# Adjacency-streaming phase: double-buffered node-feature pairs normalised in place, ReLU moved to the transpose copy, and one shared reciprocal-root chain per pair

A Trainium2 kernel in raw Bass, reviewed for correctness before it was run.

## The reference

~~~python
import numpy as np
import jax
import jax.numpy as jnp
def _softmax(x, axis=-1):
    return jax.nn.softmax(x, axis=axis)
def _gelu(x):
    return jax.nn.gelu(x, approximate=True)
def _silu(x):
    return jax.nn.silu(x)
def _sigmoid(x):
    return jax.nn.sigmoid(x)
def _layernorm(x, axis=-1, eps=1e-05):
    m = jnp.mean(x, axis=axis, keepdims=True)
    v = jnp.var(x, axis=axis, keepdims=True)
    return (x - m) / jnp.sqrt(v + eps)
def _scatter_add(tgt, idx, src, axis=0):
    return tgt.at[idx].add(src)
def _segment_sum(src, seg, n):
    return jax.ops.segment_sum(src, seg, n)
kernel_name = 'mk_adj_preln_d4_adj_r2_2c6823'
def setup_inputs(seed: int=0):
    np.random.seed(seed)
    _w = jnp.asarray
    def _rec_inputs():
        import jax
        import jax.numpy as jnp
        _gk = jax.random.key(seed)
        x = -0.0002928 + 1 * jax.random.normal(jax.random.fold_in(_gk, 1), (4096, 256), jnp.float32)
        _a = jax.random.bernoulli(jax.random.fold_in(_gk, 2), 0.000976562, (4096, 4096))
        _a = jnp.logical_or(_a, jnp.swapaxes(_a, -1, -2))
        _a = jnp.logical_or(_a, jnp.eye(4096, dtype=bool))
        _af = _a.astype(jnp.float32)
        adj = _af
        return (x, adj)
    x, adj = _rec_inputs()
    def _L0_gnn_setup():
        import jax, jax.numpy as jnp
        import numpy as np
        SIZE_U = 2048
        SIZE_V = 2048
        N = SIZE_U + SIZE_V
        C_IN = 256
        C_OUT = 256
        EDGE_P = 0.005
        LEAKY_SLOPE = 0.01
        def _xavier_uniform(key, shape):
            fan_in, fan_out = shape
            lim = float(np.sqrt(6.0 / (fan_in + fan_out)))
            return jax.random.uniform(key, shape, jnp.float32, minval=-lim, maxval=lim)
        key = jax.random.key(seed)
        k1, k2, k3, k4 = jax.random.split(key, 4)
        x = jax.random.normal(k1, (N, C_IN), jnp.float32)
        adj = (jax.random.uniform(k2, (N, N)) < EDGE_P).astype(jnp.float32)
        weightr = _xavier_uniform(k3, (C_IN, C_OUT))
        weightd = _xavier_uniform(k4, (C_IN, C_OUT))
        bias = jnp.zeros((C_OUT,), jnp.float32)
        return {'x': x, 'adj': adj, 'weightr': weightr, 'weightd': weightd, 'bias': bias}
    _L0_gnn_all = _L0_gnn_setup()
    _L0_gnn_in = {k: v for k, v in _L0_gnn_all.items() if k in ('weightr', 'weightd', 'bias')}
    del _L0_gnn_all
    def _L1_gnn_setup():
        import jax, jax.numpy as jnp
        import numpy as np
        EPS = 1e-08
        key = jax.random.key(seed)
        k1, k2, k3, k4 = jax.random.split(key, 4)
        N, IN, OUT = (4096, 256, 256)
        x = jax.random.normal(k1, (N, IN), dtype=jnp.float32)
        adj = jax.random.uniform(k2, (N, N), dtype=jnp.float32)
        W = jax.random.normal(k3, (OUT, IN), dtype=jnp.float32) * (1.0 / np.sqrt(IN))
        b = jax.random.normal(k4, (OUT,), dtype=jnp.float32) * 0.01
        return {'x': x, 'adj': adj, 'W': W, 'b': b}
    _L1_gnn_all = _L1_gnn_setup()
    _L1_gnn_in = {k: v for k, v in _L1_gnn_all.items() if k in ('W', 'b')}
    del _L1_gnn_all
    def _L2_gnn_setup():
        import jax, jax.numpy as jnp
        import numpy as np
        N, NIN, NOUT = (4096, 256, 256)
        key = jax.random.key(seed)
        k1, k2, k3 = jax.random.split(key, 3)
        H = jax.random.normal(k1, (N, NIN), dtype=jnp.float32)
        adj_matrix = jax.random.uniform(k2, (N, N), dtype=jnp.float32)
        W = jax.random.normal(k3, (NOUT, NIN), dtype=jnp.float32) / np.sqrt(NIN)
        b = jnp.zeros((NOUT,), dtype=jnp.float32)
        return {'H': H, 'adj_matrix': adj_matrix, 'W': W, 'b': b}
    _L2_gnn_all = _L2_gnn_setup()
    _L2_gnn_in = {k: v for k, v in _L2_gnn_all.items() if k in ('W', 'b')}
    del _L2_gnn_all
    def _L3_gnn_setup():
        import jax, jax.numpy as jnp
        import numpy as np
        N = 8192
        D_IN = 256
        D_OUT = 256
        AVG_DEG = 32.0
        key = jax.random.key(seed)
        k1, k2, k3, k4 = jax.random.split(key, 4)
        p = AVG_DEG / N
        adjacency = (jax.random.uniform(k1, (N, N)) < p).astype(jnp.float32)
        adjacency = jnp.maximum(adjacency, adjacency.T)
        node_degree = jnp.sum(adjacency, axis=1, keepdims=True) + 1.0
        x = jax.random.normal(k2, (N, D_IN), dtype=jnp.float32)
        W = jax.random.normal(k3, (D_IN, D_OUT), dtype=jnp.float32) * (1.0 / np.sqrt(D_IN))
        b = jax.random.normal(k4, (D_OUT,), dtype=jnp.float32) * 0.01
        return {'x': x, 'adjacency': adjacency, 'node_degree': node_degree, 'W': W, 'b': b}
    _L3_gnn_all = _L3_gnn_setup()
    _L3_gnn_in = {k: v for k, v in _L3_gnn_all.items() if k in ('W', 'b')}
    del _L3_gnn_all
    return {'x': x, 'adj': adj, 'L0_gnn_weightr': _L0_gnn_in['weightr'], 'L0_gnn_weightd': _L0_gnn_in['weightd'], 'L0_gnn_bias': _L0_gnn_in['bias'], 'L1_gnn_W': _L1_gnn_in['W'], 'L1_gnn_b': _L1_gnn_in['b'], 'L2_gnn_W': _L2_gnn_in['W'], 'L2_gnn_b': _L2_gnn_in['b'], 'L3_gnn_W': _L3_gnn_in['W'], 'L3_gnn_b': _L3_gnn_in['b']}
def reference(x, adj, L0_gnn_weightr, L0_gnn_weightd, L0_gnn_bias, L1_gnn_W, L1_gnn_b, L2_gnn_W, L2_gnn_b, L3_gnn_W, L3_gnn_b):
    import jax
    import jax.numpy as jnp
    def _L0_gnn_ref(x, adj, weightr, weightd, bias):
        import jax, jax.numpy as jnp
        import numpy as np
        SIZE_U = 2048
        SIZE_V = 2048
        N = SIZE_U + SIZE_V
        C_IN = 256
        C_OUT = 256
        EDGE_P = 0.005
        LEAKY_SLOPE = 0.01
        def _xavier_uniform(key, shape):
            fan_in, fan_out = shape
            lim = float(np.sqrt(6.0 / (fan_in + fan_out)))
            return jax.random.uniform(key, shape, jnp.float32, minval=-lim, maxval=lim)
        A = adj + jnp.eye(N, dtype=adj.dtype)
        deg = A.sum(axis=1)
        dinv = jnp.where(deg > 0, jax.lax.rsqrt(deg), 0.0)
        A = A * dinv[:, None] * dinv[None, :]
        R = x[:SIZE_U] @ weightr
        D = x[SIZE_U:] @ weightd
        h = jnp.concatenate([R, D], axis=0)
        out = A @ h + bias
        return jax.nn.leaky_relu(out, negative_slope=LEAKY_SLOPE)
    def _L1_gnn_ref(x, adj, W, b):
        import jax, jax.numpy as jnp
        import numpy as np
        EPS = 1e-08
        deg = adj.sum(axis=1)
        dis = (deg + EPS) ** (-0.5)
        a_norm = dis[:, None] * adj * dis[None, :]
        h = a_norm @ x
        return h @ W.T + b
    def _L2_gnn_ref(H, adj_matrix, W, b):
        import jax, jax.numpy as jnp
        import numpy as np
        N, NIN, NOUT = (4096, 256, 256)
        n = adj_matrix.shape[0]
        A = adj_matrix + jnp.eye(n, dtype=adj_matrix.dtype)
        deg = jnp.sum(A, axis=0)
        d = deg ** (-0.5)
        d = jnp.where(jnp.isinf(d), 0.0, d)
        A = d[:, None] * A * d[None, :]
        Hm = A @ H
        out = jnp.tanh(Hm @ W.T + b)
        return out
    def _L3_gnn_ref(x, adjacency, node_degree, W, b):
        import jax, jax.numpy as jnp
        import numpy as np
        N = 8192
        D_IN = 256
        D_OUT = 256
        AVG_DEG = 32.0
        n = adjacency.shape[0]
        a_hat = adjacency + jnp.eye(n, dtype=adjacency.dtype)
        dinv = jax.lax.rsqrt(node_degree)
        a_norm = dinv * a_hat * dinv
        pooled = a_norm @ x + x
        return jax.nn.relu(pooled @ W + b)
    deg = jnp.maximum((adj != 0).astype(jnp.float32).sum(-1), 1.0)
    h = jnp.maximum(_layernorm(x, axis=-1), 0.0)
    x = x + _L0_gnn_ref(h, adj, L0_gnn_weightr, L0_gnn_weightd, L0_gnn_bias)
    h = jnp.maximum(_layernorm(x, axis=-1), 0.0)
    x = x + _L1_gnn_ref(h, adj, L1_gnn_W, L1_gnn_b)
    h = jnp.maximum(_layernorm(x, axis=-1), 0.0)
    x = x + _L2_gnn_ref(h, adj, L2_gnn_W, L2_gnn_b)
    h = jnp.maximum(_layernorm(x, axis=-1), 0.0)
    x = x + _L3_gnn_ref(h, adj, deg[..., None], L3_gnn_W, L3_gnn_b)
    return x
_drawn_inputs = setup_inputs
def setup_inputs(seed=0):
    import zlib
    import numpy as np
    out = dict(_drawn_inputs(seed))
    spreads = {'L0_gnn_bias': (0.0, 0.1), 'L2_gnn_b': (0.0, 0.1)}
    factors = {'L1_gnn_b': 8.0, 'L3_gnn_b': 8.0}
    for name, (base, spread) in spreads.items():
        noise = np.random.default_rng([zlib.crc32(name.encode()), seed]).standard_normal(out[name].shape)
        drawn = base * np.exp(spread * noise) if base else spread * noise
        out[name] = jnp.asarray(drawn.astype(out[name].dtype))
    for name, factor in factors.items():
        out[name] = (out[name] * factor).astype(out[name].dtype)
    return out
~~~

## The kernel before

This version passed the check below.

~~~python
import concourse.bass as bass
from concourse import mybir
from contextlib import ExitStack
P = 128
N = 4096
C = 256
T = N // P
KT = C // P
CHUNK = 512
CT = CHUNK // P
NCH = N // CHUNK
STREAMED = 3
H_BOUND = C ** 0.5
G_SCALE = 2.0 ** 15 / H_BOUND
LN_EPS = 1e-5
LEAK = 0.01
F32 = mybir.dt.float32
F16 = mybir.dt.float16
F8 = mybir.dt.float8e4
I32 = mybir.dt.int32
ALU = mybir.AluOpType
ACT = mybir.ActivationFunctionType
AX = mybir.AxisListType
def build(nc, x_in, adj, wr, wd, b0, w1t, b1, w2t, b2, w3, b3, out):
    ctx = ExitStack()
    with ctx:
        def sb(name, shape, dt):
            return ctx.enter_context(nc.sbuf_tensor(name, shape, dt))
        def sem(name):
            return ctx.enter_context(nc.semaphore(name))
        x_dram = nc.dram_tensor("x_between_layers", (N, C), F32, kind="Internal").ap()
        g_dram = nc.dram_tensor("g_next", (NCH, P, CT * 2 * C), F16, kind="Internal").ap()
        a8 = sb("a8", [P, T, N], F8)
        g = sb("g", [P, T, 2, C], F16)
        arena = sb("arena", [P, 4 * (N // 2)], F32)
        stage = arena[:, :].rearrange("p (s n) -> p s n", s=4)
        def part(first, words):
            return arena[:, first:first + words]
        CW = CT * C
        pooledT = part(0, 2 * CW).rearrange("p (b k n) -> p b k n", b=2, k=KT)
        x = part(2 * CW, 2 * CW).rearrange("p (b t c) -> p b t c", b=2, t=CT)
        u = part(4 * CW, CW).rearrange("p (t c) -> p t c", t=CT)
        gfull = part(5 * CW, CW).rearrange("p (t c) -> p t c", t=CT)
        g_out = part(6 * CW, CW).bitcast(F16).rearrange("p (t s c) -> p t s c", t=CT, s=2)
        diag = part(7 * CW, CW).bitcast(F16).rearrange("p (b t m n) -> p b t m n", b=2, t=CT, m=2)
        w_proj = sb("w_proj", [P, 4, KT, C], F32)
        y0 = w_proj[:, 0]
        x_pair = w_proj[:, 1]
        w_in = w_proj[:, 2:4]
        bias = sb("bias", [P, 4, C], F32)
        hn = bias[:, 0:2, :]
        hT = bias[:, 2:4, :].rearrange("p a c -> p (a c)").rearrange("p (k b n) -> p k b n", k=KT, b=2)
        ident = sb("ident", [P, P], F32)
        rowsum = sb("rowsum", [P, T, 2], F32)
        deg1 = sb("deg1", [P, T], F32)
        deg = sb("deg", [P, T], F32)
        deg_hi = sb("deg_hi", [P, T], F16)
        deg_hi32 = sb("deg_hi32", [P, T], F32)
        deg_lo32 = sb("deg_lo32", [P, T], F32)
        dinv1 = sb("dinv1", [P, T], F32)
        dinv = sb("dinv", [P, T], F32)
        out_scale = sb("out_scale", [P, 4, T], F32)
        g_scale = sb("g_scale", [P, 4, T], F32)
        wmax_part = sb("wmax_part", [P, 1], F32)
        wmax = sb("wmax", [P, 2], F32)
        stats = sb("stats", [P, CT, 6], F32)
        mv = sb("mv", [P, CT, 2], F32)
        var = sb("var", [P, CT], F32)
        rstd = sb("rstd", [P, CT], F32)
        ln_scale = sb("ln_scale", [P, CT], F32)
        newton_a = sb("newton_a", [P, T], F32)
        newton_b = sb("newton_b", [P, T], F32)
        bank = [ctx.enter_context(nc.psum_tensor(f"bank{k}", [P, CHUNK], F32)) for k in range(8)]
        def acc(ch):
            k = 2 * ((ch + 1) % 2)
            return bank[k], bank[k + 1]
        def acc_streamed(ch):
            return bank[2 * ch], bank[2 * ch + 1]
        def y_of(ch, q):
            return bank[4 + 2 * ((ch + 1) % 2) + q // 2][:, (q % 2) * C:(q % 2 + 1) * C]
        hT_bank, y0_bank = bank[6], bank[7]
        w_in_loaded = sem("w_in_loaded")
        bias_in = sem("bias_in")
        proj_in = sem("proj_in")
        x_pair_in = sem("x_pair_in")
        stage_in = [sem(f"stage_in{s}") for s in range(4)]
        x_in_sb = [sem("x_in_sb0"), sem("x_in_sb1")]
        x_stored = [sem("x_stored0"), sem("x_stored1")]
        g_spilled = sem("g_spilled")
        g_in = [sem(f"g_in{k}") for k in range(NCH)]
        ident_made = sem("ident_made")
        wmax_part_made = sem("wmax_part_made")
        wmax_made = sem("wmax_made")
        diag_added = sem("diag_added")
        a8_made = sem("a8_made")
        streamed = sem("streamed")
        h_made = sem("h_made")
        hT_done = sem("hT_done")
        hT_copied = sem("hT_copied")
        y0_done = sem("y0_done")
        g0_made = sem("g0_made")
        proj_ident_made = sem("proj_ident_made")
        scales_made = sem("scales_made")
        acc_done = sem("acc_done")
        group_used = sem("group_used")
        diag_patched = sem("diag_patched")
        pooled_made = sem("pooled_made")
        y_done = sem("y_done")
        y_read = sem("y_read")
        tanh_in = sem("tanh_in")
        tanh_done = sem("tanh_done")
        gfull_made = sem("gfull_made")
        hi_made = sem("hi_made")
        g_made = sem("g_made")
        x_made = sem("x_made")
        diag_made = sem("diag_made")
        waits_past = sem("waits_past")
        dve_step = sem("dve_step")
        pool_step = sem("pool_step")
        block = ctx.enter_context(nc.Block())
        adj_pairs = adj.rearrange("(i b p) (h n) -> i b p h n", b=2, p=P, h=2)
        x_in_pairs = x_in.rearrange("(i b p) c -> i p b c", p=P, b=2)
        def chunks_of(a):
            return a.rearrange("(n t p) c -> n p t c", p=P, t=CT)
        def wait_past(eng, sem_, value):
            eng.wait_ge(sem_, value)
            if not isinstance(value, int):
                eng.sem_inc(waits_past, 1)
        @block.sync
        def _(sp):
            for k, w in enumerate((wr, wd)):
                sp.dma_start(w_in[:, k], w.rearrange("(k p) n -> p k n", p=P)).then_inc(w_in_loaded, 16)
            sp.dma_start(x_pair, x_in_pairs[0]).then_inc(x_pair_in, 16)
            def load_pair(i, first):
                for s in range(4):
                    if not first:
                        sp.wait_ge(a8_made, i * 4 + (s - 3))
                    sp.dma_start(stage[:, s, :], adj_pairs[i, s // 2, :, s % 2, :]) \
                        .then_inc(stage_in[s], 16)
            def load_x_pair(i):
                sp.wait_ge(h_made, i)
                sp.dma_start(x_pair, x_in_pairs[i]).then_inc(x_pair_in, 16)
            load_pair(0, True)
            load_x_pair(1)
            with nc.sync.Fori(1, T // 2 - 1) as i:
                load_x_pair(i + 1)
                load_pair(i, False)
            load_pair(T // 2 - 1, False)
            sp.wait_ge(a8_made, 2 * T)
            for b in range(2):
                sp.dma_start(x[:, b], chunks_of(x_in)[b]).then_inc(x_in_sb[b], 16)
            sp.wait_ge(y0_done, T // 2)
            for l, b in enumerate((b0, b1, b2, b3)):
                sp.dma_start(bias[:, l, :], b.rearrange("(a c) -> a c", a=1).to_broadcast([P, C])) \
                    .then_inc(bias_in, 16)
            for k, w in enumerate((w1t, w2t, w3)):
                sp.dma_start(w_proj[:, k + 1], w.rearrange("(k p) n -> p k n", p=P)).then_inc(proj_in, 16)
            def after_chunk(layer, ch, b, src, src_ch):
                n = ch + layer * NCH
                sp.wait_ge(x_made, n + 1)
                sp.dma_start(chunks_of(x_dram if layer < 3 else out)[ch], x[:, b]).then_inc(x_stored[b], 16)
                if layer < 3:
                    sp.wait_ge(g_made, n + 1)
                    sp.dma_start(g_dram[ch], g_out.rearrange("p t s c -> p (t s c)")).then_inc(g_spilled, 16)
                if src is not None:
                    sp.wait_ge(x_stored[b], (ch - b) * 8 + (16 + layer * (NCH // 2) * 16))
                    sp.dma_start(x[:, b], chunks_of(src)[src_ch]).then_inc(x_in_sb[b], 16)
            for layer in range(4):
                src = x_in if layer == 0 else x_dram
                with nc.sync.Fori(0, NCH // 2 - 1) as pair:
                    for b in range(2):
                        after_chunk(layer, pair * 2 + b, b, src, pair * 2 + (b + 2))
                for b in range(2):
                    after_chunk(layer, NCH - 2 + b, b, x_dram if layer < 3 else None, b)
            for b in range(2):
                sp.wait_ge(x_stored[b], 16 * 4 * (NCH // 2))
        @block.gpsimd
        def _(pool):
            pool.memset(ident[:, :], 0.0).then_inc(pool_step, 1)
            pool.wait_ge(pool_step, 1)
            pool.affine_select(out=ident[:, :], in_=ident[:, :], compare_op=ALU.not_equal, fill=1.0,
                               base=0, pattern=[[-1, P]], channel_multiplier=1).then_inc(ident_made, 1)
            pool.wait_ge(wmax_part_made, 1)
            pool.partition_all_reduce(wmax[:, 0:1], wmax_part[:, 0:1], P,
                                      bass.bass_isa.ReduceOp.max).then_inc(wmax_made, 1)
            pool.wait_ge(ident_made, 1)
            def add_ident(i, b):
                for h in range(2):
                    pool.wait_ge(stage_in[2 * b + h], i * 16 + 16)
                rows = stage[:, 2 * b:2 * b + 2, :].rearrange("p s n -> p (s n)")
                at = rows[:, bass.ds(i * (2 * P) + b * P, P)]
                pool.tensor_tensor(at, at, ident[:, :], ALU.add).then_inc(diag_added, 1)
            with nc.gpsimd.Fori(0, T // 2) as i:
                for b in range(2):
                    add_ident(i, b)
            def patch_diagonal(layer, ch):
                if layer == 0 and ch < STREAMED:
                    pool.wait_ge(streamed, T)
                else:
                    pool.wait_ge(acc_done, layer * NCH + ch + 1 - STREAMED)
                for j in range(ch * CT, (ch + 1) * CT):
                    at = a8[:, j, j * P:(j + 1) * P]
                    last = pool.tensor_tensor(at, at, ident[:, :], ALU.subtract if layer == 0 else ALU.add,
                                              saturate=False)
                last.then_inc(diag_patched, 1)
            def bring_back(layer, k):
                group = g[:, k * CT:(k + 1) * CT].rearrange("p t s c -> p (t s c)")
                if k < NCH - 1:
                    pool.wait_ge(group_used, layer * (NCH - 1) + k + 1)
                    pool.wait_ge(g_spilled, 16 * (layer * NCH + k + 1))
                    pool.dma_start(group, g_dram[k]).then_inc(g_in[k], 16)
                else:
                    pool.wait_ge(acc_done, (layer + 1) * NCH - STREAMED)
                    pool.wait_ge(g_made, (layer + 1) * NCH)
                    pool.dma_start(group, g_out.rearrange("p t s c -> p (t s c)")).then_inc(g_in[k], 16)
            for layer in range(3):
                if layer < 2:
                    for ch in range(NCH - 1):
                        patch_diagonal(layer, ch)
                for k in range(NCH - 1):
                    bring_back(layer, k)
                if layer < 2:
                    patch_diagonal(layer, NCH - 1)
                bring_back(layer, NCH - 1)
        @block.tensor
        def _(pe):
            def transpose_h(i):
                pe.wait_ge(h_made, i + 1)
                if i >= 1:
                    pe.wait_ge(hT_copied, i)
                for k in range(KT):
                    for b in range(2):
                        last = nc.tensor.transpose(hT_bank[:, (k * 2 + b) * P:(k * 2 + b + 1) * P],
                                                   hn[:, b, k * P:(k + 1) * P], ident[:, :])
                last.then_inc(hT_done, 1)
            def input_product(i):
                pe.wait_ge(hT_copied, i + 1)
                for b in range(2):
                    for k in range(KT):
                        last = nc.tensor.matmul(y0_bank[:, b * C:(b + 1) * C], hT[:, k, b, :],
                                                w_in[:, i // (T // 4), k, :],
                                                start=(k == 0), stop=(k == KT - 1))
                last.then_inc(y0_done, 1)
            def pool_block(banks, ch, j, last_block=True):
                for c in range(KT):
                    for s in range(2):
                        done = nc.tensor.matmul(banks[c][:, :], g[:, j, s, c * P:(c + 1) * P],
                                                a8[:, j, ch * CHUNK:(ch + 1) * CHUNK],
                                                start=(j == 0 and s == 0),
                                                stop=(last_block and j == T - 1 and s == 1))
                return done
            pe.wait_ge(ident_made, 1)
            pe.wait_ge(w_in_loaded, 16 * 2)
            transpose_h(0)
            input_product(0)
            transpose_h(1)
            for i in range(T // 2):
                pe.wait_ge(g0_made, i + 1)
                if i + 1 < T // 2:
                    input_product(i + 1)
                for b in range(2):
                    j = 2 * i + b
                    pe.wait_ge(a8_made, 2 * j + 2)
                    for ch in range(STREAMED):
                        last = pool_block(acc_streamed(ch), ch, j)
                    last.then_inc(streamed, 1)
                    if b == 0 and i + 2 < T // 2:
                        transpose_h(i + 2)
            def pool_chunk(layer, ch, n, before, diagonal):
                if n is not None:
                    wait_past(pe, pooled_made, n * 2 - 2)
                if layer is not None and not diagonal:
                    wait_past(pe, diag_patched, (layer - 1) * NCH + (ch + 1))
                last_of_layer = ch == NCH - 1
                for j in range(T):
                    if layer is not None and j % CT == 0:
                        wait_past(pe, g_in[j // CT], layer * 16)
                    done = pool_block(acc(ch), ch, j, last_block=not diagonal)
                    if last_of_layer and j % CT == CT - 1 and j != T - 1 and not diagonal:
                        done.then_inc(group_used, 1)
                    for at, step in before:
                        if j == at:
                            step()
                if diagonal:
                    for q in range(CT):
                        for c in range(KT):
                            for s in range(2):
                                for m in range(2):
                                    done = nc.tensor.matmul(
                                        acc(ch)[c][:, q * P:(q + 1) * P],
                                        g[:, ch * CT + q, s, c * P:(c + 1) * P], diag[:, ch % 2, q, m, :],
                                        start=False, stop=(q == CT - 1 and s == 1 and m == 1))
                done.then_inc(acc_done, 1)
            def project(ch, n, weights):
                pe.wait_ge(pooled_made, n * 2 + 2)
                pe.wait_ge(y_read, n - 1)
                for q in range(CT):
                    for k in range(KT):
                        done = nc.tensor.matmul(y_of(ch, q), pooledT[:, ch % 2, k, q * P:(q + 1) * P],
                                                weights[:, k, :], start=(k == 0), stop=(k == KT - 1))
                done.then_inc(y_done, 1)
            def untranspose(ch):
                pe.wait_ge(pooled_made, ch * 2 + 2)
                if ch == 1:
                    pe.wait_ge(pooled_made, 2 * STREAMED)
                if ch >= 2:
                    pe.wait_ge(y_read, ch - 1)
                for q in range(CT):
                    for k in range(KT):
                        done = nc.tensor.transpose(y_of(ch, q)[:, k * P:(k + 1) * P],
                                                   pooledT[:, ch % 2, k, q * P:(q + 1) * P], ident[:, :])
                done.then_inc(y_done, 1)
            for ch in range(STREAMED, NCH):
                if ch == STREAMED:
                    pe.wait_ge(pooled_made, 2)
                    before = [(3, lambda: untranspose(0)), (7, lambda: untranspose(1)),
                              (15, lambda: untranspose(2))]
                    pool_chunk(None, ch, None, before, False)
                else:
                    pool_chunk(None, ch, ch, [(3, lambda: untranspose(ch - 1))], False)
            def pool_layer(layer, diagonal):
                for ch in range(NCH):
                    n = layer * NCH + ch
                    w = w_proj[:, layer - 1] if ch == 0 else w_proj[:, layer]
                    before = [(3, lambda: project(ch - 1, n - 1, w))]
                    if diagonal:
                        before.append((T - 1, lambda: pe.wait_ge(diag_made, ch + 1)))
                    pool_chunk(layer, ch, n, before, diagonal)
            pe.wait_ge(proj_in, 16 * 3)
            pe.wait_ge(proj_ident_made, 1)
            with nc.tensor.Fori(1, 3) as layer:
                pool_layer(layer, False)
            pool_layer(3, True)
            project(NCH - 1, 4 * NCH - 1, w_proj[:, 3])
        @block.scalar
        def _(act):
            def convert(j):
                act.wait_ge(diag_added, j + 1)
                for h in range(2):
                    nc.scalar.activation(a8[:, j, h * (N // 2):(h + 1) * (N // 2)],
                                         stage[:, 2 * (j % 2) + h, :], ACT.Copy,
                                         accum_out=rowsum[:, j, h:h + 1], saturate=False) \
                        .then_inc(a8_made, 1)
            def copy_hT(i):
                act.wait_ge(hT_done, i + 1)
                if i > 0:
                    act.wait_ge(y0_done, i)
                nc.scalar.copy(hT.rearrange("p k b n -> p (k b n)"), hT_bank[:, :]).then_inc(hT_copied, 1)
            copy_hT(0)
            for j in range(T):
                convert(j)
                if j % 2 == 0 and j // 2 + 1 < T // 2:
                    copy_hT(j // 2 + 1)
            act.wait_ge(streamed, T)
            act.wait_ge(scales_made, 1)
            for ch in range(STREAMED):
                if ch == 2:
                    act.wait_ge(y_done, 1)
                for c in range(KT):
                    nc.scalar.copy(pooledT[:, ch % 2, c, :], acc_streamed(ch)[c][:, :]).then_inc(pooled_made, 1)
            def copy_pooled(parity, n):
                act.wait_ge(acc_done, n - (STREAMED - 1))
                act.wait_ge(y_done, n - 1)
                for c in range(KT):
                    nc.scalar.copy(pooledT[:, parity, c, :], acc(parity)[c][:, :]).then_inc(pooled_made, 1)
            def g_hi(layer, n):
                if layer == 3:
                    return
                if layer == 2:
                    act.wait_ge(tanh_in, n - (2 * NCH - 1))
                    nc.scalar.activation(u[:, :, :], u[:, :, :], ACT.Tanh).then_inc(tanh_done, 1)
                act.wait_ge(gfull_made, n + 1)
                if layer > 0 or not isinstance(n, int) or n > 0:
                    act.wait_ge(g_spilled, n * 16)
                nc.scalar.activation(g_out[:, :, 0, :], gfull[:, :, :], ACT.Relu).then_inc(hi_made, 1)
            for ch in range(STREAMED + 1):
                if ch == STREAMED:
                    copy_pooled(ch % 2, ch)
                g_hi(0, ch)
            for layer in range(4):
                if 0 < layer < 3:
                    act.wait_ge(g_in[NCH - 1], 16 * layer)
                with nc.scalar.Fori((STREAMED + 1) // 2 if layer == 0 else 0, NCH // 2) as pair:
                    for b in range(2):
                        n = pair * 2 + (layer * NCH + b)
                        copy_pooled(b, n)
                        g_hi(layer, n)
        @block.vector
        def _(dve):
            class Steps:
                def __init__(self):
                    self.base, self.taken = 0, 0
                def after(self, ins, before_norm=False):
                    ins.then_inc(dve_step, 1)
                    self.taken += 1
                    if before_norm:
                        wait_past(dve, dve_step, self.base + self.taken)
                    else:
                        dve.wait_ge(dve_step, self.base + self.taken)
                def loop(self, start, stop, body, per_pass):
                    total = self.base + self.taken
                    with nc.vector.Fori(start, stop) as i:
                        self.base = (i - start) * per_pass + total
                        self.taken = 0
                        body(i)
                        assert self.taken == per_pass, (self.taken, per_pass)
                    self.base = 0
                    self.taken = total + per_pass * (stop - start)
            st = Steps()
            after = st.after
            V = nc.vector
            def rsqrt(dst, src, a, b):
                after(V.tensor_scalar(a.bitcast(I32), src.bitcast(I32), 1, None, ALU.logical_shift_right))
                after(V.tensor_scalar(dst.bitcast(I32), a.bitcast(I32), -1.0, float(0x5f3759df),
                                      ALU.mult, ALU.add))
                for _ in range(3):
                    after(V.tensor_tensor(a, dst, dst, ALU.mult))
                    after(V.scalar_tensor_tensor(b, a, -0.5, src, ALU.mult, ALU.mult))
                    after(V.scalar_tensor_tensor(dst, b, 1.5, dst, ALU.add, ALU.mult))
            RSQRT_STEPS = 11
            def norm_stats(tiles, n):
                for q in range(n):
                    last = V.bn_stats(stats[:, q, :], tiles[:, q, :])
                after(last, before_norm=True)
                for q in range(n):
                    last = V.bn_aggr(mv[:, q, :], stats[:, q, :])
                after(last)
                after(V.tensor_scalar(var[:, 0:n], mv[:, 0:n, 1], LN_EPS, None, ALU.add))
                rsqrt(rstd[:, 0:n], var[:, 0:n], newton_a[:, 0:n], newton_b[:, 0:n])
            NORM_STEPS = 3 + RSQRT_STEPS
            def norm_pair(i, first):
                wait_past(dve, x_pair_in, i * 16 + 16)
                norm_stats(x_pair, 2)
                if not first:
                    dve.wait_ge(hT_done, i)
                for b in range(2):
                    last = V.tensor_scalar(hn[:, b, :], x_pair[:, b, :], mv[:, b, 0:1],
                                           rstd[:, b:b + 1], ALU.subtract, ALU.mult)
                after(last)
                V.tensor_scalar(hn[:, :, :], hn[:, :, :], 0.0, None, ALU.max).then_inc(h_made, 1)
            def g_pair(i):
                dve.wait_ge(a8_made, i * 4 + 4)
                cols = bass.ds(i * 2, 2)
                after(V.tensor_tensor(deg1[:, cols], rowsum[:, cols, 0], rowsum[:, cols, 1], ALU.add))
                rsqrt(dinv1[:, cols], deg1[:, cols], newton_a[:, 0:2], newton_b[:, 0:2])
                after(V.tensor_scalar(g_scale[:, 0, cols], dinv1[:, cols], wmax[:, 1:2], None, ALU.mult))
                dve.wait_ge(y0_done, i + 1)
                for b in range(2):
                    last = V.tensor_scalar(y0[:, b, :], y0_bank[:, b * C:(b + 1) * C],
                                           g_scale[:, 0, bass.ds(i * 2 + b, 1)], None, ALU.mult)
                after(last)
                pair = g[:, cols]
                after(V.tensor_copy(pair[:, :, 0, :], y0[:, :, :]))
                V.tensor_tensor(pair[:, :, 1, :], y0[:, :, :], pair[:, :, 0, :], ALU.subtract) \
                    .then_inc(g0_made, 1)
                dve.wait_ge(g0_made, i + 1)
            dve.wait_ge(w_in_loaded, 16 * 2)
            V.tensor_reduce(wmax_part[:, 0:1], w_in.rearrange("p a k n -> p (a k n)"), AX.X, ALU.max,
                            apply_absolute_value=True).then_inc(wmax_part_made, 1)
            norm_pair(0, True)
            norm_pair(1, False)
            dve.wait_ge(wmax_made, 1)
            after(V.tensor_scalar(wmax[:, 0:1], wmax[:, 0:1], C * 2.0 ** -15, 1e-30, ALU.mult, ALU.max))
            after(V.reciprocal(wmax[:, 1:2], wmax[:, 0:1]))
            def pair_body(i):
                g_pair(i - 1)
                norm_pair(i + 1, False)
            G_STEPS = 1 + RSQRT_STEPS + 3
            st.loop(1, T // 2 - 1, pair_body, G_STEPS + NORM_STEPS + 1)
            g_pair(T // 2 - 2)
            g_pair(T // 2 - 1)
            after(V.tensor_scalar(deg[:, :], deg1[:, :], -1.0, 1.0, ALU.add, ALU.max))
            V.tensor_scalar(out_scale[:, 0, :], dinv1[:, :], wmax[:, 0:1], None, ALU.mult) \
                .then_inc(scales_made, 1)
            rsqrt(dinv[:, :], deg[:, :], newton_a[:, :], newton_b[:, :])
            V.tensor_scalar(out_scale[:, 1, :], dinv[:, :], 1.0 / G_SCALE, None, ALU.mult)
            V.tensor_scalar(out_scale[:, 2, :], dinv1[:, :], 1.0 / G_SCALE, None, ALU.mult)
            after(V.reciprocal(newton_a[:, :], deg[:, :]))
            V.tensor_scalar(out_scale[:, 3, :], newton_a[:, :], 1.0 / G_SCALE, None, ALU.mult)
            V.tensor_scalar(g_scale[:, 1, :], dinv[:, :], G_SCALE, None, ALU.mult)
            V.tensor_scalar(g_scale[:, 2, :], dinv1[:, :], G_SCALE, None, ALU.mult)
            V.memset(g_scale[:, 3, :], G_SCALE)
            after(V.tensor_copy(deg_hi[:, :], deg[:, :]))
            after(V.tensor_copy(deg_hi32[:, :], deg_hi[:, :]))
            after(V.tensor_tensor(deg_lo32[:, :], deg[:, :], deg_hi32[:, :], ALU.subtract))
            after(V.memset(w_proj[:, 0, :, :], 0.0))
            for k in range(KT):
                last = V.tensor_copy(w_proj[:, 0, k, k * P:(k + 1) * P], ident[:, :])
            last.then_inc(proj_ident_made, 1)
            dve.wait_ge(bias_in, 16 * 4)
            def make_diag(ch, parity):
                for q in range(CT):
                    t = ch * CT + q
                    V.tensor_scalar(diag[:, parity, q, 0, :], ident[:, :], deg_hi32[:, bass.ds(t, 1)], None, ALU.mult)
                    last = V.tensor_scalar(diag[:, parity, q, 1, :], ident[:, :], deg_lo32[:, bass.ds(t, 1)],
                                           None, ALU.mult)
                last.then_inc(diag_made, 1)
            def finish(layer, ch, parity):
                n = ch + layer * NCH
                t = ch * CT
                xs = x[:, parity]
                dve.wait_ge(y_done, n + 1)
                for q in range(CT):
                    last = V.scalar_tensor_tensor(u[:, q, :], y_of(parity, q), out_scale[:, layer, bass.ds(t + q, 1)],
                                                  bias[:, layer, :], ALU.mult, ALU.add)
                last.then_inc(y_read, 1)
                dve.wait_ge(y_read, n + 1)
                if layer == 0:
                    after(V.scalar_tensor_tensor(u[:, :, :], u[:, :, :], LEAK, u[:, :, :], ALU.mult, ALU.max))
                elif layer == 2:
                    V.tensor_copy(stats[:, 0, 0:1], u[:, CT - 1, 0:1]).then_inc(tanh_in, 1)
                    dve.wait_ge(tanh_done, ch + 1)
                dve.wait_ge(x_in_sb[parity], (n - parity) * 8 + 16)
                if layer == 3:
                    V.scalar_tensor_tensor(xs, u[:, :, :], 0.0, xs, ALU.max, ALU.add).then_inc(x_made, 1)
                    dve.wait_ge(x_made, n + 1)
                    return
                V.tensor_tensor(xs, u[:, :, :], xs, ALU.add).then_inc(x_made, 1)
                wait_past(dve, x_made, n + 1)
                norm_stats(xs, CT)
                after(V.tensor_tensor(ln_scale[:, :], rstd[:, 0:CT], g_scale[:, layer + 1, bass.ds(t, CT)], ALU.mult))
                for q in range(CT):
                    last = V.tensor_scalar(gfull[:, q, :], xs[:, q, :], mv[:, q, 0:1],
                                           ln_scale[:, q:q + 1], ALU.subtract, ALU.mult)
                last.then_inc(gfull_made, 1)
                dve.wait_ge(gfull_made, n + 1)
                dve.wait_ge(hi_made, n + 1)
                V.scalar_tensor_tensor(g_out[:, :, 1, :], gfull[:, :, :], 0.0, g_out[:, :, 0, :],
                                       ALU.max, ALU.subtract).then_inc(g_made, 1)
                dve.wait_ge(g_made, n + 1)
            for ch in range(STREAMED + 1):
                finish(0, ch, ch % 2)
            finish_steps = [2 + NORM_STEPS, 1 + NORM_STEPS, 1 + NORM_STEPS, 0]
            for layer in range(4):
                def pair_of_chunks(pair):
                    for b in range(2):
                        ch = pair * 2 + b
                        if layer == 3:
                            dve.wait_ge(acc_done, ch + (3 * NCH + 1 - STREAMED))
                        finish(layer, ch, b)
                        if layer == 3:
                            make_diag_ahead(ch, b)
                def make_diag_ahead(ch, b):
                    make_diag(ch + 2, b)
                if layer < 3:
                    st.loop((STREAMED + 1) // 2 if layer == 0 else 0, NCH // 2, pair_of_chunks,
                            2 * finish_steps[layer])
                else:
                    for b in range(2):
                        make_diag(b, b)
                    st.loop(0, NCH // 2 - 1, pair_of_chunks, 0)
                    for b in range(2):
                        finish(3, NCH - 2 + b, b)
_INS = ["x", "adj", "L0_gnn_weightr", "L0_gnn_weightd", "L0_gnn_bias", "L1_gnn_W", "L1_gnn_b",
        "L2_gnn_W", "L2_gnn_b", "L3_gnn_W", "L3_gnn_b"]
def kernel(**inputs):
    import numpy as _np
    import concourse.bacc as _bacc
    from concourse import mybir as _mybir
    from concourse.bass_utils import run_bass_kernel_spmd as _run
    nc = _bacc.Bacc("TRN2", target_bir_lowering=False, num_devices=1)
    arrays, args = {}, []
    for name in _INS:
        a = _np.asarray(inputs[name])
        if name in ("L1_gnn_W", "L2_gnn_W"):
            a = a.T
        a = _np.ascontiguousarray(a)
        arrays[f"in_{name}"] = a
        args.append(nc.dram_tensor(f"in_{name}", a.shape, _mybir.dt.from_np(a.dtype), kind="ExternalInput").ap())
    out = nc.dram_tensor("out", (4096, 256), _mybir.dt.float32, kind="ExternalOutput").ap()
    build(nc, *args, out)
    r = _run(nc, [arrays], core_ids=[0])
    return r.results[0]["out"]
~~~

## The change

The first phase streams the adjacency while it normalises the node features, transposes them and forms the first layer's operand. This version gives the feature pairs two buffers, normalises them in place, and applies ReLU when ScalarE copies the transposes out of PSUM, so the separate normalised buffer goes away. VectorE runs one Newton reciprocal root over four columns, two for the layer norm of pair i and two for the degrees of pair i-2, which shortens its dependent chain. The freed space is regrouped into one six-slot tensor that later holds the projection weights and biases.

~~~diff
--- before.py
+++ after.py
@@ -42,15 +42,15 @@
         u = part(4 * CW, CW).rearrange("p (t c) -> p t c", t=CT)
         gfull = part(5 * CW, CW).rearrange("p (t c) -> p t c", t=CT)
         g_out = part(6 * CW, CW).bitcast(F16).rearrange("p (t s c) -> p t s c", t=CT, s=2)
         diag = part(7 * CW, CW).bitcast(F16).rearrange("p (b t m n) -> p b t m n", b=2, t=CT, m=2)
-        w_proj = sb("w_proj", [P, 4, KT, C], F32)
-        y0 = w_proj[:, 0]
-        x_pair = w_proj[:, 1]
-        w_in = w_proj[:, 2:4]
-        bias = sb("bias", [P, 4, C], F32)
-        hn = bias[:, 0:2, :]
-        hT = bias[:, 2:4, :].rearrange("p a c -> p (a c)").rearrange("p (k b n) -> p k b n", k=KT, b=2)
+        slots = sb("slots", [P, 6, KT, C], F32)
+        y0 = slots[:, 0]
+        x_pairs = slots[:, 1:3]
+        w_in = slots[:, 3:5]
+        hT = slots[:, 5].rearrange("p a c -> p (a c)").rearrange("p (k b n) -> p k b n", k=KT, b=2)
+        w_proj = slots[:, 0:4]
+        bias = slots[:, 4:6].rearrange("p s a c -> p (s a) c")
         ident = sb("ident", [P, P], F32)
         rowsum = sb("rowsum", [P, T, 2], F32)
         deg1 = sb("deg1", [P, T], F32)
         deg = sb("deg", [P, T], F32)
@@ -64,10 +64,11 @@
         wmax_part = sb("wmax_part", [P, 1], F32)
         wmax = sb("wmax", [P, 2], F32)
         stats = sb("stats", [P, CT, 6], F32)
         mv = sb("mv", [P, CT, 2], F32)
-        var = sb("var", [P, CT], F32)
-        rstd = sb("rstd", [P, CT], F32)
+        radicand = sb("radicand", [P, CT], F32)
+        root = sb("root", [P, CT], F32)
+        y0_scale = sb("y0_scale", [P, 2], F32)
         ln_scale = sb("ln_scale", [P, CT], F32)
         newton_a = sb("newton_a", [P, T], F32)
         newton_b = sb("newton_b", [P, T], F32)
         bank = [ctx.enter_context(nc.psum_tensor(f"bank{k}", [P, CHUNK], F32)) for k in range(8)]
@@ -81,9 +82,9 @@
         hT_bank, y0_bank = bank[6], bank[7]
         w_in_loaded = sem("w_in_loaded")
         bias_in = sem("bias_in")
         proj_in = sem("proj_in")
-        x_pair_in = sem("x_pair_in")
+        x_pair_in = [sem("x_pair_in0"), sem("x_pair_in1")]
         stage_in = [sem(f"stage_in{s}") for s in range(4)]
         x_in_sb = [sem("x_in_sb0"), sem("x_in_sb1")]
         x_stored = [sem("x_stored0"), sem("x_stored1")]
         g_spilled = sem("g_spilled")
@@ -129,24 +130,23 @@
         @block.sync
         def _(sp):
             for k, w in enumerate((wr, wd)):
                 sp.dma_start(w_in[:, k], w.rearrange("(k p) n -> p k n", p=P)).then_inc(w_in_loaded, 16)
-            sp.dma_start(x_pair, x_in_pairs[0]).then_inc(x_pair_in, 16)
+            sp.dma_start(x_pairs[:, 0], x_in_pairs[0]).then_inc(x_pair_in[0], 16)
+            sp.dma_start(x_pairs[:, 1], x_in_pairs[1]).then_inc(x_pair_in[1], 16)
             def load_pair(i, first):
                 for s in range(4):
                     if not first:
                         sp.wait_ge(a8_made, i * 4 + (s - 3))
                     sp.dma_start(stage[:, s, :], adj_pairs[i, s // 2, :, s % 2, :]) \
                         .then_inc(stage_in[s], 16)
-            def load_x_pair(i):
-                sp.wait_ge(h_made, i)
-                sp.dma_start(x_pair, x_in_pairs[i]).then_inc(x_pair_in, 16)
             load_pair(0, True)
-            load_x_pair(1)
-            with nc.sync.Fori(1, T // 2 - 1) as i:
-                load_x_pair(i + 1)
-                load_pair(i, False)
-            load_pair(T // 2 - 1, False)
+            load_pair(1, False)
+            with nc.sync.Fori(1, T // 4) as m:
+                for b in range(2):
+                    sp.wait_ge(hT_done, m * 2 + (b - 1))
+                    sp.dma_start(x_pairs[:, b], x_in_pairs[m * 2 + b]).then_inc(x_pair_in[b], 16)
+                    load_pair(m * 2 + b, False)
             sp.wait_ge(a8_made, 2 * T)
             for b in range(2):
                 sp.dma_start(x[:, b], chunks_of(x_in)[b]).then_inc(x_in_sb[b], 16)
             sp.wait_ge(y0_done, T // 2)
@@ -230,9 +230,9 @@
                     pe.wait_ge(hT_copied, i)
                 for k in range(KT):
                     for b in range(2):
                         last = nc.tensor.transpose(hT_bank[:, (k * 2 + b) * P:(k * 2 + b + 1) * P],
-                                                   hn[:, b, k * P:(k + 1) * P], ident[:, :])
+                                                   x_pairs[:, i % 2, b, k * P:(k + 1) * P], ident[:, :])
                 last.then_inc(hT_done, 1)
             def input_product(i):
                 pe.wait_ge(hT_copied, i + 1)
                 for b in range(2):
@@ -344,9 +344,10 @@
             def copy_hT(i):
                 act.wait_ge(hT_done, i + 1)
                 if i > 0:
                     act.wait_ge(y0_done, i)
-                nc.scalar.copy(hT.rearrange("p k b n -> p (k b n)"), hT_bank[:, :]).then_inc(hT_copied, 1)
+                nc.scalar.activation(hT.rearrange("p k b n -> p (k b n)"), hT_bank[:, :], ACT.Relu) \
+                    .then_inc(hT_copied, 1)
             copy_hT(0)
             for j in range(T):
                 convert(j)
                 if j % 2 == 0 and j // 2 + 1 < T // 2:
@@ -417,59 +418,60 @@
                     after(V.tensor_tensor(a, dst, dst, ALU.mult))
                     after(V.scalar_tensor_tensor(b, a, -0.5, src, ALU.mult, ALU.mult))
                     after(V.scalar_tensor_tensor(dst, b, 1.5, dst, ALU.add, ALU.mult))
             RSQRT_STEPS = 11
-            def norm_stats(tiles, n):
+            def norm_stats(tiles, n, var_out):
                 for q in range(n):
                     last = V.bn_stats(stats[:, q, :], tiles[:, q, :])
                 after(last, before_norm=True)
                 for q in range(n):
                     last = V.bn_aggr(mv[:, q, :], stats[:, q, :])
                 after(last)
-                after(V.tensor_scalar(var[:, 0:n], mv[:, 0:n, 1], LN_EPS, None, ALU.add))
-                rsqrt(rstd[:, 0:n], var[:, 0:n], newton_a[:, 0:n], newton_b[:, 0:n])
-            NORM_STEPS = 3 + RSQRT_STEPS
-            def norm_pair(i, first):
-                wait_past(dve, x_pair_in, i * 16 + 16)
-                norm_stats(x_pair, 2)
-                if not first:
-                    dve.wait_ge(hT_done, i)
-                for b in range(2):
-                    last = V.tensor_scalar(hn[:, b, :], x_pair[:, b, :], mv[:, b, 0:1],
-                                           rstd[:, b:b + 1], ALU.subtract, ALU.mult)
-                after(last)
-                V.tensor_scalar(hn[:, :, :], hn[:, :, :], 0.0, None, ALU.max).then_inc(h_made, 1)
-            def g_pair(i):
-                dve.wait_ge(a8_made, i * 4 + 4)
-                cols = bass.ds(i * 2, 2)
-                after(V.tensor_tensor(deg1[:, cols], rowsum[:, cols, 0], rowsum[:, cols, 1], ALU.add))
-                rsqrt(dinv1[:, cols], deg1[:, cols], newton_a[:, 0:2], newton_b[:, 0:2])
-                after(V.tensor_scalar(g_scale[:, 0, cols], dinv1[:, cols], wmax[:, 1:2], None, ALU.mult))
-                dve.wait_ge(y0_done, i + 1)
-                for b in range(2):
-                    last = V.tensor_scalar(y0[:, b, :], y0_bank[:, b * C:(b + 1) * C],
-                                           g_scale[:, 0, bass.ds(i * 2 + b, 1)], None, ALU.mult)
-                after(last)
-                pair = g[:, cols]
-                after(V.tensor_copy(pair[:, :, 0, :], y0[:, :, :]))
-                V.tensor_tensor(pair[:, :, 1, :], y0[:, :, :], pair[:, :, 0, :], ALU.subtract) \
-                    .then_inc(g0_made, 1)
-                dve.wait_ge(g0_made, i + 1)
+                after(V.tensor_scalar(var_out, mv[:, 0:n, 1], LN_EPS, None, ALU.add))
             dve.wait_ge(w_in_loaded, 16 * 2)
             V.tensor_reduce(wmax_part[:, 0:1], w_in.rearrange("p a k n -> p (a k n)"), AX.X, ALU.max,
                             apply_absolute_value=True).then_inc(wmax_part_made, 1)
-            norm_pair(0, True)
-            norm_pair(1, False)
             dve.wait_ge(wmax_made, 1)
             after(V.tensor_scalar(wmax[:, 0:1], wmax[:, 0:1], C * 2.0 ** -15, 1e-30, ALU.mult, ALU.max))
             after(V.reciprocal(wmax[:, 1:2], wmax[:, 0:1]))
-            def pair_body(i):
-                g_pair(i - 1)
-                norm_pair(i + 1, False)
-            G_STEPS = 1 + RSQRT_STEPS + 3
-            st.loop(1, T // 2 - 1, pair_body, G_STEPS + NORM_STEPS + 1)
-            g_pair(T // 2 - 2)
-            g_pair(T // 2 - 1)
+            def pair_step(i, parity, norm, weigh):
+                if norm:
+                    tiles = x_pairs[:, parity]
+                    wait_past(dve, x_pair_in[parity], (i - parity) * 8 + 16)
+                    norm_stats(tiles, 2, radicand[:, 2:4])
+                if weigh:
+                    cols = bass.ds((i - 2) * 2, 2)
+                    dve.wait_ge(a8_made, i * 4 - 4)
+                    after(V.tensor_tensor(radicand[:, 0:2], rowsum[:, cols, 0], rowsum[:, cols, 1], ALU.add))
+                    V.tensor_copy(deg1[:, cols], radicand[:, 0:2])
+                used = slice(0 if weigh else 2, 4 if norm else 2)
+                rsqrt(root[:, used], radicand[:, used], newton_a[:, used], newton_b[:, used])
+                if norm:
+                    for b in range(2):
+                        last = V.tensor_scalar(tiles[:, b, :], tiles[:, b, :], mv[:, b, 0:1],
+                                               root[:, 2 + b:3 + b], ALU.subtract, ALU.mult)
+                    last.then_inc(h_made, 1)
+                if weigh:
+                    V.tensor_copy(dinv1[:, cols], root[:, 0:2])
+                    after(V.tensor_scalar(y0_scale[:, :], root[:, 0:2], wmax[:, 1:2], None, ALU.mult))
+                    dve.wait_ge(y0_done, i - 1)
+                    for b in range(2):
+                        last = V.tensor_scalar(y0[:, b, :], y0_bank[:, b * C:(b + 1) * C],
+                                               y0_scale[:, b:b + 1], None, ALU.mult)
+                    after(last)
+                    pair = g[:, cols]
+                    after(V.tensor_copy(pair[:, :, 0, :], y0[:, :, :]))
+                    V.tensor_tensor(pair[:, :, 1, :], y0[:, :, :], pair[:, :, 0, :], ALU.subtract) \
+                        .then_inc(g0_made, 1)
+                    dve.wait_ge(g0_made, i - 1)
+            pair_step(0, 0, True, False)
+            dve.wait_ge(h_made, 1)
+            pair_step(1, 1, True, False)
+            dve.wait_ge(h_made, 2)
+            st.loop(1, T // 4, lambda m: [pair_step(m * 2 + b, b, True, True) for b in range(2)],
+                    2 * (3 + 1 + RSQRT_STEPS + 3))
+            for i in (T // 2, T // 2 + 1):
+                pair_step(i, i % 2, False, True)
             after(V.tensor_scalar(deg[:, :], deg1[:, :], -1.0, 1.0, ALU.add, ALU.max))
             V.tensor_scalar(out_scale[:, 0, :], dinv1[:, :], wmax[:, 0:1], None, ALU.mult) \
                 .then_inc(scales_made, 1)
             rsqrt(dinv[:, :], deg[:, :], newton_a[:, :], newton_b[:, :])
@@ -516,10 +518,11 @@
                     dve.wait_ge(x_made, n + 1)
                     return
                 V.tensor_tensor(xs, u[:, :, :], xs, ALU.add).then_inc(x_made, 1)
                 wait_past(dve, x_made, n + 1)
-                norm_stats(xs, CT)
-                after(V.tensor_tensor(ln_scale[:, :], rstd[:, 0:CT], g_scale[:, layer + 1, bass.ds(t, CT)], ALU.mult))
+                norm_stats(xs, CT, radicand[:, 0:CT])
+                rsqrt(root[:, 0:CT], radicand[:, 0:CT], newton_a[:, 0:CT], newton_b[:, 0:CT])
+                after(V.tensor_tensor(ln_scale[:, :], root[:, 0:CT], g_scale[:, layer + 1, bass.ds(t, CT)], ALU.mult))
                 for q in range(CT):
                     last = V.tensor_scalar(gfull[:, q, :], xs[:, q, :], mv[:, q, 0:1],
                                            ln_scale[:, q:q + 1], ALU.subtract, ALU.mult)
                 last.then_inc(gfull_made, 1)
@@ -529,9 +532,10 @@
                                        ALU.max, ALU.subtract).then_inc(g_made, 1)
                 dve.wait_ge(g_made, n + 1)
             for ch in range(STREAMED + 1):
                 finish(0, ch, ch % 2)
-            finish_steps = [2 + NORM_STEPS, 1 + NORM_STEPS, 1 + NORM_STEPS, 0]
+            norm_steps = 3 + RSQRT_STEPS + 1
+            finish_steps = [1 + norm_steps, norm_steps, norm_steps, 0]
             for layer in range(4):
                 def pair_of_chunks(pair):
                     for b in range(2):
                         ch = pair * 2 + b
~~~

## The check

The check is the build for the chip, then a run in the instruction-level simulator with its race detector on. The run must end, and the outputs must be finite and agree with the reference within bounds. The ways it can end:

A. it passes
B. a data race: two accesses to the same memory (SBUF, PSUM or DRAM) that nothing orders, a PSUM bank conflict among them
C. a semaphore race: a wait that different increments can meet, or an increment or clear that is not ordered with a wait and can change what the wait sees
D. deadlock or hang: instructions wait on each other for ever, whether the build finds the cycle, the simulator stops, or the run times out
E. NaN or inf turns up in an output or on the way
F. wrong values: finite, but they differ from the reference by more than the check allows
G. a read of memory that was never written or still holds another tile's data, or an access out of bounds
H. the build refuses the kernel: no space, an operand or instruction that the hardware rules do not allow, or a check of the builder such as low-precision accumulation
I. the chip stops the program with an error

## The review, before the run

**Slot aliasing.** `slots` holds y0 (0), x_pairs (1–2), w_in (3–4) and hT (5). Later, projection loads overwrite slots 1–3 and bias loads overwrite 4–5.
- Both loads follow `sp.wait_ge(y0_done, T // 2)`, which is the last input product. By then PE has finished every read of w_in, hT and x_pairs.
- VectorE's `tensor_reduce` over w_in precedes its `h_made` increments, so the same chain covers it.
- Slot 0 is rewritten only by VectorE, after `dve.wait_ge(g0_made, i - 1)` has reached 16.

**x_pairs reuse.** The load of pair i waits for `hT_done >= m * 2 + (b - 1)`, which is i-1. That count means transposes 0..i-2 are done, and pair i-2 was the buffer's last user. Those transposes waited for `h_made`, which follows VectorE's statistics read and in-place write. DMA after VectorE and DMA after PE are therefore both ordered.

**Semaphore values.**
- `x_pair_in[parity]` is waited at `(i - parity) * 8 + 16`, which is 16(m+1). It gains 16 per load, and the next load follows the previous wait through `hT_done`.
- `h_made` rises once per pair, on the second `tensor_scalar`. VectorE is in order, and `gfull_made` already relies on the same pattern.
- The weigh half uses pair i-2. `a8_made` at 4i-4, `y0_done` at i-1 and `g0_made` at i-1 all match that pair.

**Step counts.** The merged step takes 3 (statistics) + 1 (row sum) + 11 (root) + 3 = 18, so 36 per pass, as passed to `st.loop`. In `finish`, 3+11+1 = 15, plus 1 for the leaky step in layer 0, gives [16, 15, 15, 0]. The assertion holds.

**Deadlock.** This is the place that deserves the least trust, because the norm of pair i now precedes the weighing of pair i-2.
- Step 2 needs x pair 2, which SP issues after `load_pair(1, False)`, so after `a8_made` reaches 4.
- That needs `convert(1)`, behind `copy_hT(1)`, which needs `hT_done` 2 and `y0_done` 1. PE supplies both before its loop, from steps 0 and 1.
- In general, x load i sits behind `a8_made` 4(i-1), hence behind `copy_hT(i-1)`. That needs transpose i-1 and product i-2, both in PE trip i-3, which needs `g0_made` i-2 from step i-1. Every dependency points backwards.
- The loop covers i = 2..15, and steps 16 and 17 weigh pairs 14 and 15. All 16 pairs are normalised and weighed.

**PSUM.** Transpose i waits for `hT_copied >= i`. Product i+1 waits for `g0_made >= i+1`, so VectorE has finished with `y0_bank`. Both guards are unchanged.

**VectorE hazards.**
- `radicand`, `root` and `mv` are read after a step wait. They are rewritten only after a later step of the same queue has been waited for.
- The two opening norm-only steps have explicit `h_made` waits.
- `deg1` and `dinv1` copies precede the waited `y0_scale` instruction.
- Register waits ahead of `bn_stats` and `bn_aggr` still go through `wait_past`.

**Uninitialised reads.** `used` is 2:4, 0:4 or 0:2, always columns just written. Row 0 of `g_scale` is no longer written, but only rows 1–3 are read.

**Shapes and space.** x_pairs[:, b] is [P, 2, C], matching `x_in_pairs[i]`. The bias view merges two contiguous axes. The six slots take 12 KiB, the same as the former 8 + 4, and `y0_scale` adds 8 bytes. The total is about 207 KiB, against roughly 208 usable by the Trainium skill's SBUF page. Dynamic `w_proj[:, layer]` now indexes a view, and views are already indexed dynamically elsewhere. The doubled loop bodies use more registers, a small build risk.

**Numerics.** ReLU after a transpose equals ReLU before it. The in-place `tensor_scalar` has identical source and destination patterns. The scale factors are unchanged: degree root times `wmax[:, 1:2]`. Relu with default bias is already used by `g_hi`.

Chances: A 88%, B 3%, C 2%, D 2%, E 0.5%, F 1.5%, G 0.5%, H 2%, I 0.5%.

Forecast: A

## The result

The version passed the check.

## Why

The version passed the build, the simulator and its race detector. No run with a line left out is shown, so the account below rests on that pass and on counting in the code. Each slip described is not run.

**Deadlock.** `pair_step` for pair i normalises pair i and weighs pair i-2. Three code orders decide whether that can proceed.
- SP places `load_pair(i-1)` before the load of feature pair i. Its last wait is `a8_made` at 4(i-1), which is convert(2i-3).
- ScalarE places `copy_hT(i-1)` before that convert. It needs `hT_done` i and `y0_done` i-1.
- PE runs transpose i-1 and product i-2 in its trip i-3 (ahead of its loop for i = 2), behind `g0_made` i-2. VectorE gives that count in step i-1.

Every count that step i needs from another engine therefore leads back to VectorE's step i-1 or earlier.

Two slips would close a cycle.
- Suppose SP issued feature pair i after `load_pair(i, False)`. That load needs `a8_made` 4i, so convert(2i-1), which stands behind `copy_hT(i)`. That copy needs transpose i, hence `h_made` i+1 from step i, which would be waiting for the load.
- Suppose a step weighed pair i-1. Its wait would become `a8_made` 4i ahead of the shared root chain. The same `copy_hT(i)` would then wait for the normalisation behind that chain.

**Reuse of `x_pairs`.** The line `sp.wait_ge(hT_done, m * 2 + (b - 1))` is a wait for i-1, so transposes 0..i-2 are done. Pair i-2 was the buffer's last user. Its VectorE read and write precede `h_made`, which PE awaited. The ordering has a second support: the preceding `load_pair(i-1)` already implies `hT_done` i through `copy_hT(i-1)`. On this reading, loosening this wait alone would not open a race.

**Waits of the weighing half.** Inside the loop, the arrival of pair i already implies `a8_made` 4i-4 and `y0_done` i-1, by the same SP and ScalarE order. Steps 16 and 17 load no features, so the explicit waits matter there.
- Step 16 needs `a8_made` 60, while the load for step 15 implied only 56. A wait four lower would let VectorE read row sums that nothing orders after ScalarE.
- Step 17 needs `y0_done` 16. No later `copy_hT` supplies it, so only `dve.wait_ge(y0_done, i - 1)` keeps VectorE off `y0_bank` while PE writes it.

**Shared columns.** `used` is 2:4, 0:4 or 0:2, so the root reads only written columns. The normalisation uses `root[:, 2 + b:3 + b]` and the weighing uses `root[:, 0:2]`. Swapping these halves would make the opening norm-only steps read columns of `root` that were never written, and would use the wrong roots once both halves are in use.

**Step counts.** A merged step calls `after` 3 + 1 + 11 + 3 = 18 times, and two steps give the 36 passed to `st.loop`. In `finish` the counts are 16, 15 and 15. `assert self.taken == per_pass` would refuse a miscount inside a loop.

**Slots.** Weight and bias loads follow `sp.wait_ge(y0_done, T // 2)`. By then PE has read every `x_pairs`, `w_in` and `hT` value. Slot 0 is rewritten only by VectorE, after `g0_made` reaches 16.

**Numerics.** ReLU commutes with a transpose. Layer 0 uses `y0_scale`, and `finish` reads only rows 1 to 3 of `g_scale`, so the unwritten row 0 is never read.

The evidence does not settle which waits are needed. It gives no measured error against the reference, and it does not show whether the new order is faster.

## On a chip

No chip run is shown. The code takes a wait on the last of several VectorE instructions to cover the earlier ones, as in `after(last)` and `last.then_inc(h_made, 1)`; the Trainium skill's VectorE page warns that reads after writes on that engine can be stale without a semaphore, and nothing shown settles the grouped form on hardware. Speed on the chip is likewise open.

## The review in hindsight

The forecast was right. The deciding step was the deadlock trace: "That needs transpose i-1 and product i-2, both in PE trip i-3, which needs `g0_made` i-2 from step i-1." It went through SP order, ScalarE order and PE order with real counts, at the place it had named as least trustworthy, and showed that the counts step i takes from other engines do not depend on that step's own result.

The check that steps 16 and 17 weigh pairs 14 and 15 also mattered, since the old loop and its two closing calls were replaced.

One thing could be sharper. The review credits the reuse of `x_pairs` to the `hT_done` wait and stops there. The trace it used for deadlock also shows that `load_pair(i-1)` already implies a stronger count. It likewise lists the waits of the weighing half as matching without noting that they bear weight mainly in the last two steps. Neither point changes the forecast.

## What to carry to other kernels

When two stages of a pipeline are merged into one chain, write down for step i every count it waits for, and follow each count through the in-order queues of the other engines. A count that leads back to work step i does after that wait closes a cycle, so look for one. Check the closing trips separately, because a wait that other ordering implies inside the loop can be the only guard once the loads have stopped.
